# A change to a kernel

A Trainium2 kernel in raw Bass. Each change is traced through the code before it is run; then its result is given, and at the end why.

## The inputs

The reference program's inputs, by name, type and shape:

~~~text
L0_attn_x: float32 [4, 512, 128]
L0_attn_Wqa: float32 [128, 64]
L0_attn_Wqb: float32 [64, 128]
L0_attn_Wkva: float32 [128, 32]
L0_attn_Wkvb: float32 [32, 64]
L0_attn_Wout: float32 [128, 128]
L0_attn_bout: float32 [128]
L0_ffn_wi: float32 [512, 128]
L0_ffn_bi: float32 [512]
L0_ffn_wo: float32 [128, 512]
L0_ffn_bo: float32 [128]
L0_ffn_lora_A: float32 [8, 16, 128]
L0_ffn_lora_B: float32 [8, 512, 16]
L0_ffn_gate_w: float32 [8, 128]
L0_ffn_gate_b: float32 [8]
~~~

## The kernel

This version passes the check below. Parts that the changes do not touch are left out, as marked.

~~~python
from contextlib import ExitStack
import concourse.bass as bass
from concourse import mybir
ALU = mybir.AluOpType
ACT = mybir.ActivationFunctionType
AX = mybir.AxisListType
F32 = mybir.dt.float32
BF16 = mybir.dt.bfloat16
P = 128
LN_EPS = 1e-5
MASKED = -1e30
# ... lines 12 to 23 stand in the diff
    if k < 3:
        return 1, 2 * (k - 1), 2, 2 * P
# ... lines 26 to 34 left out
def bass_preln_attention_moe_lora(nc: bass.Bass, x, w_q, w_kv, w_big, rows, tables, y):
    B, _, T, E = x.shape
    S = T * P
    D = 8
    H = E // D
    G = 4
    HG = H // G
    HK = H + G
    QL = w_q.shape[0]
    KVL = w_kv.shape[0]
    NE = 8
    R = P // NE
    FC = 4
    QKV = (HK + G) * D
    SCALE = float(D) ** -0.5
    assert S == 512 and E == P and HG == 4 and T == 4
    with ExitStack() as ctx:
        def sb(name, shape, dt=F32):
            return ctx.enter_context(nc.sbuf_tensor(name, shape, dt))
        def sem(name):
            return ctx.enter_context(nc.semaphore(name))
# ... lines 56 to 68 left out
        tab_sb = sb("tab_sb", [P, 2 * T * D + NE])
        cos_t = tab_sb[:, 0:T * D].rearrange("p (t o d) -> p t o d", t=T, o=1)
        sin_t = tab_sb[:, T * D:2 * T * D].rearrange("p (t o d) -> p t o d", t=T, o=1)
# ... lines 72 to 75 left out
        ident_f = sb("ident_f", [P, P])
        ident_b = sb("ident_b", [P, P], BF16)
        mask_b = sb("mask_b", [P, HG, P], BF16)
        neg_half = sb("neg_half", [P, T])
        x_sb = sb("x_sb", [P, T, E])
        st1 = sb("st1", [P, T, 6])
        mv1 = sb("mv1", [P, T, 2])
        ve1 = sb("ve1", [P, T])
        rstd1 = sb("rstd1", [P, T])
        xn1 = sb("xn1", [P, T, E])
        xn1_t = sb("xn1_t", [P, S])
        raw = sb("raw", [P, T, QKV])
        rot_a = sb("rot_a", [P, T, HK, D])
        rot_b = sb("rot_b", [P, T, HK, D])
        rq = sb("rq", [P, T * H, D])
        rk = sb("rk", [P, T * G, D])
        rest_q = sb("rest_q", [P, T * H, D])
        rest_k = sb("rest_k", [P, T * G, D])
        q_parts = sb("q_parts", [P, T * H, SLOTS * D], BF16)
        k_parts = sb("k_parts", [P, T * G, 2, SLOTS * D], BF16)
        q_t = sb("q_t", [P, G, 2, S], BF16)
        k_t = sb("k_t", [P, G, 2, S], BF16)
        v_aug = sb("v_aug", [P, T, G, 32])
# ... lines 99 to 109 left out
        x1 = sb("x1", [P, T, E])
        st2 = sb("st2", [P, T, 6])
        mv2 = sb("mv2", [P, T, 2])
        ve2 = sb("ve2", [P, T])
        rstd2 = sb("rstd2", [P, T])
        xn2 = sb("xn2", [P, T, E])
        xn2_t = sb("xn2_t", [P, S])
        logit = sb("logit", [P, T, NE])
# ... lines 118 to 124 left out
        gate = sb("gate", [P, T])
        tie = sb("tie", [P, T, NE])
        tmax = sb("tmax", [P, T])
        hot1 = sb("hot1", [P, T, NE])
        hot2 = sb("hot2", [P, T, NE])
        hot_d = sb("hot_d", [P, T, NE])
        u1 = sb("u1", [P, T, NE, R])
        ud = sb("ud", [P, T, NE, R])
        u1_t = sb("u1_t", [P, S])
        ud_t = sb("ud_t", [P, S])
        relu1 = sb("relu1", [P, FC, S])
        hid = sb("hid", [P, FC, S])
        ffn = sb("ffn", [P, T, E])
        gated = sb("gated", [P, T, E])
        y_sb = sb("y_sb", [P, T, E])
        max_ps = ctx.enter_context(nc.psum_tensor("max_ps", [P, 2, S], F32))
        sc_ps = ctx.enter_context(nc.psum_tensor("sc_ps", [P, 2, S], F32))
        pv_ps = ctx.enter_context(nc.psum_tensor("pv_ps", [P, S], F32))
        a_ps = ctx.enter_context(nc.psum_tensor("a_ps", [P, S], F32))
# ... lines 144 to 154 stand in the diff
        const_done = sem("const_done")
        a_full = sem("a_full")
# ... lines 157 to 159 left out
        logit_read = sem("logit_read")
# ... lines 161 to 168 left out
        stats1 = sem("stats1")
        rstd1_done = sem("rstd1_done")
        xn1_done = sem("xn1_done")
        xn1t_done = sem("xn1t_done")
        raw_done = sem("raw_done")
        rope_done = sem("rope_done")
        v_done = sem("v_done")
        parts_done = sem("parts_done")
        qt_done = sem("qt_done")
        kt_done = sem("kt_done")
# ... lines 179 to 183 left out
        stats2 = sem("stats2")
        rstd2_done = sem("rstd2_done")
# ... lines 186 to 189 left out
        u_done = sem("u_done")
        ut_done = sem("ut_done")
        relu_done = sem("relu_done")
        hid_done = sem("hid_done")
        ffn_done = sem("ffn_done")
        y_done = sem("y_done")
        c_prep = sem("c_prep")
        c_max = sem("c_max")
        c_att = sem("c_att")
        c_ffn = sem("c_ffn")
        c_pool = sem("c_pool")
        c_pool2 = sem("c_pool2")
        HEAD_START = [(stats2, 1), (hid_done, FC), (ffn_done, 1), (y_done, 1), (y_out, 16)]
        block = ctx.enter_context(nc.Block())
        def a_jobs(first, last):
            jobs = []
            for g in range(G):
                if not (last and g >= 2):
# ... lines 208 to 219 stand in the diff
            if isinstance(b, int) and b < 0:
                return PRO_JOBS.index((name, g))
            if isinstance(b, int) and b == B:
                return (len(PRO_JOBS) + len(a_jobs(True, False)) + (B - 2) * len(a_jobs(False, False))
                        + len(a_jobs(False, True)))
            first, last = isinstance(b, int) and b == 0, isinstance(b, int) and b == B - 1
# ... lines 226 to 256 left out
        def f_previous(b, name):
# ... lines 258 to 262 left out
            if before[0] == "c":
                if before[-1] == "+":
# ... lines 265 to 271 stand in the diff
                eng.wait_ge(semaphore, value)
        def wait_apart(eng, semaphore, value):
# ... lines 274 to 285 stand in the diff
                wait_from(sp, xn1_done, b)
                sp.dma_start(x_sb[:, :, :], x[b]).then_inc(x_in, 16)
            def load_residual(b):
                wait_from(sp, bias_added, b)
                sp.dma_start(x_res[:, :, :], x[b]).then_inc(xres_in, 16)
            def max_rows(n, g):
                sp.wait_ge(maxt_done, n + 1)
                for c in range(2):
                    r = 64 * c + MAX_ROW
                    sp.dma_start(q_t[r:r + 3, g, :, :], max_t[3 * c:3 * c + 3, :, :]).then_inc(max_rows_in, 16)
            def store(b):
                sp.wait_ge(y_done, b + 2)
# ... lines 298 to 314 left out
            sp.wait_ge(y_out, 16 * (B + 1))
        @block.gpsimd
        def _(pool):
            n_setup = 0
            for semaphore, count in HEAD_START:
                pool.sem_inc(semaphore, count)
            def done(ins):
# ... lines 322 to 367 stand in the diff
                v = raw[:, :, HK * D:QKV].rearrange("p t (g d) -> p t g d", d=D)
                nc.gpsimd.tensor_copy(v_aug[:, :, g0:g1, 0:D], v[:, :, g0:g1, :]).then_inc(v_done, 1)
            def clear_later_keys(n, g, k):
# ... lines 371 to 377 left out
                    v = pr[:, u0:u1_, col:col + P]
                nc.gpsimd.affine_select(out=v, in_=v, compare_op=ALU.is_ge, fill=0.0, base=0,
# ... lines 380 to 399 stand in the diff
                    if g == 0 and not first:
                        add_out_bias(b - 1)
                    if g == 0 and not last:
                        rstd1_of(b + 1)
                    clear_later_keys(n, g, 0)
                    if g == 0 and not first:
# ... lines 406 to 423 stand in the diff
            with pool.Fori(1, B - 1) as b:
                step(b)
# ... lines 426 to 432 stand in the diff
                act.wait_ge(a_full, a_index(b, name, g) + 1)
            def xn1_t_copy(b, step):
                a_read(step, "xn1_t")
                nc.scalar.activation(xn1_t[:, :], a_ps[:, :], ACT.Copy).then_inc(xn1t_done, 1)
            def raw_copy(b, step, j):
                a_read(step, "qkv", j)
                if j == 0:
                    wait_from(act, rope_done, b)
                    wait_from(act, v_done, 2 * b)
                nc.scalar.activation(raw[:, 2 * j:2 * j + 2, :],
                                     a_ps[:, 0:2 * QKV].rearrange("p (t c) -> p t c", t=2), ACT.Copy)\
                  .then_inc(raw_done, 1)
            def k_t_copy(n, step, slot, g):
                a_read(step, "k_t", slot)
                wait_from(act, sc_full, EXP_UNITS * (n - 3))
                nc.scalar.activation(k_t[0:64, g, 0, :], a_bf[0:64, 0:S], ACT.Copy)
                nc.scalar.activation(k_t[64:P, g, 1, :], a_bf[64:P, 0:S], ACT.Copy).then_inc(kt_done, 1)
            def max_t_copy(n, step, slot):
                a_read(step, "max_t", slot)
                wait_from(act, max_rows_in, 32 * n)
                nc.scalar.activation(max_t[:, :, :], a_bf[0:6, :].rearrange("p (a q) -> p a q", a=2), ACT.Copy)\
                  .then_inc(maxt_done, 1)
# ... lines 455 to 464 left out
            def f_copy(b, name, out, ready):
                bank, k = f_use(b, name)
                act.wait_ge(f_full[bank], k + 1)
                nc.scalar.activation(out[:, :], f_ps[:, bank, :], ACT.Copy).then_inc(ready, 1)
            def router_exp(b):
                act.wait_ge(logit_done, b + 1)
                nc.scalar.activation(ex[:, :, :], logit[:, :, :], ACT.Exp).then_inc(ex_done, 1)
            def relu(b, c):
                bank, k = f_use(b, f"c{c}")
                act.wait_ge(f_full[bank], k + 1)
                act.wait_ge(hid_done, FC * (b + 1))
# ... lines 476 to 490 stand in the diff
            def step(b, first=False, last=False):
# ... lines 492 to 523 stand in the diff
            step(B - 1, last=True)
            o_copy(4 * B - 1)
            for g in range(G):
                for p in range(NPOS):
                    ffn_task(B - 1, g, p)
        @block.vector
        def _(dve):
            def norm_stats(xs, st, mv, chain, k, ready):
                for t in range(T):
                    last = nc.vector.bn_stats(st[:, t, :], xs[:, t, :])
                last.then_inc(chain, 1)
                wait_apart(dve, chain, k)
                for t in range(T):
                    last = nc.vector.bn_aggr(mv[:, t, :], st[:, t, :])
                last.then_inc(ready, 1)
            def normalise(xs, mv, rs, out, ready):
                for t in range(T):
                    last = nc.vector.tensor_scalar(out[:, t, :], xs[:, t, :], mv[:, t, 0:1], rs[:, t:t + 1],
# ... lines 542 to 594 stand in the diff
                nc.vector.tensor_copy(q_t[:, g, :, :].rearrange("p a q -> p (a q)"), a_bf[:, :])\
                  .then_inc(qt_done, 1)
            def max_unit(n, g, k):
                t, h0, nh, width = max_place(k)
                dve.wait_ge(max_full, MAX_UNITS * n + k + 1)
                if k == 0:
                    wait_from(dve, max_parts_done, n)
                src = max_ps[:, (g + k) % 2, 0:nh * width].rearrange("p (h k) -> p h k", h=nh)
                nc.vector.tensor_reduce(neg_max[:, t, h0:h0 + nh], src, AX.X, ALU.max, negate=True)\
                  .then_inc(max_done, 1)
            def split_max(n):
# ... lines 606 to 616 left out
            def normalise_att(n, b, step, slot, g):
# ... lines 618 to 623 left out
                nc.vector.tensor_tensor(att[:, :, HG * g:HG * g + HG, :], v[:, :, :, 0:D],
                                        rcp[:, :, :].rearrange("p t (h o) -> p t h o", o=1)
                                        .to_broadcast([P, T, HG, D]), ALU.mult).then_inc(att_done, 1)
            FFN_CHAIN = 14
            def residual(b):
                bank, k = f_use(b, "x1")
                dve.wait_ge(f_full[bank], k + 1)
                dve.wait_ge(bias_added, b + 1)
# ... lines 632 to 637 stand in the diff
                dve.wait_ge(rstd2_done, b + 1)
                normalise(x1, mv2, rstd2, xn2, xn2_done)
# ... lines 640 to 653 stand in the diff
                                            gate_b_row.rearrange("p (o e) -> p o e", o=1).to_broadcast([P, T, NE]),
                                            ALU.add).then_inc(logit_read, 1)
                    dve.wait_ge(logit_read, b + 1)
# ... lines 657 to 663 stand in the diff
                    nc.vector.reciprocal(ersum[:, :], esum[:, :])
# ... lines 665 to 689 stand in the diff
                nc.vector.scalar_tensor_tensor(out=hid[:, c, :], in0=f_ps[:, bank, :], scalar=neg_bi[:, c:c + 1],
                                               in1=relu1[:, c, :], op0=ALU.max, op1=ALU.add).then_inc(hid_done, 1)
# ... lines 692 to 754 stand in the diff
            step(B - 1, last=True)
            normalise_att(4 * B - 1, B - 1, B, 0, 3)
            for g in range(G):
# ... lines 758 to 760 left out
        def _(pe):
            def a_write(step, name, g=0):
                wait_from(pe, *a_previous(step, name, g))
            def xn1_transpose(b, step):
                a_write(step, "xn1_t")
                pe.wait_ge(xn1_done, b + 1)
                for t in range(T):
                    last = nc.tensor.transpose(a_ps[:, t * P:(t + 1) * P], xn1[:, t, :], ident_f[:, :])
                last.then_inc(a_full, 1)
            def project(b, step, j):
                a_write(step, "qkv", j)
                pe.wait_ge(xn1t_done, b + 1)
                for i in range(2):
                    t = 2 * j + i
                    last = nc.tensor.matmul(a_ps[:, i * QKV:(i + 1) * QKV], xn1_t[:, t * P:(t + 1) * P], wqkv[:, :],
                                            start=True, stop=True)
                last.then_inc(a_full, 1)
# ... lines 778 to 786 left out
            def k_transpose(b, step, slot, g):
                a_write(step, "k_t", slot)
                for t in range(T):
                    last = nc.tensor.transpose(a_bf[:, t * P:(t + 1) * P],
                                               k_parts[:, t * G + g, :, :].rearrange("p e r -> p (e r)"), ident_b[:, :])
                last.then_inc(a_full, 1)
# ... lines 793 to 845 left out
            def f_transpose(b, name, src, ready, value):
                bank = f_write(b, name)
                pe.wait_ge(ready, value)
                for t in range(T):
                    last = nc.tensor.transpose(f_ps[:, bank, t * P:(t + 1) * P], src(t), ident_f[:, :])
                last.then_inc(f_full[bank], 1)
# ... lines 852 to 858 left out
            def first_expert(b, c):
                bank = f_write(b, f"c{c}")
                nc.tensor.matmul(f_ps[:, bank, :], wi_t[:, c, :], xn2_t[:, :], start=True, stop=False, skip_group_check=True)
                pe.wait_ge(ut_done, 2 * b + 1)
                nc.tensor.matmul(f_ps[:, bank, :], lb_t[:, c, :], u1_t[:, :], start=False, stop=False,
                                 skip_group_check=True).then_inc(f_full[bank], 1)
            def second_expert(b, c):
                bank = f_write(b, f"c{c}+")
                pe.wait_ge(ut_done, 2 * b + 2)
                nc.tensor.matmul(f_ps[:, bank, :], lb_t[:, c, :], ud_t[:, :], start=False, stop=True,
                                 skip_group_check=True).then_inc(f_full[bank], 1)
            def down(b, t):
# ... lines 871 to 879 left out
            def ffn_task(b, g, p):
                if (g, p) == (0, 7):
# ... lines 882 to 929 stand in the diff
            nc.tensor.matmul(f_ps[:, 0, 0:P], wq_in[:, 0:P], wq_in[:, P:2 * P], start=True, stop=True)
# ... lines 931 to 951 stand in the diff
                step(b)
            step(B - 1, last=True)
            for k in range(T):
                weigh_values(4 * B - 1, B - 1, G - 1, k)
# ... lines 956 to 959 left out
def kernel(**inputs):
# ... lines 961 to 965 left out
    B, S, E = x.shape
    T = S // P
    G, D = 4, 8
    H = E // D
    NE, R, _ = w["L0_ffn_lora_A"].shape
# ... lines 971 to 1006 left out
~~~

## The check

Each version is built for the chip and then run in the instruction-level simulator with its race detector on. The run must end, and the outputs must be finite and agree with the reference within bounds. A version can fail by a data race, a semaphore race, a deadlock, NaN or inf, wrong values, a read of memory that it has not written, or a refusal by the build. The simulator fills memory that was never written with NaN and refuses most reads of bytes that still belong to an earlier tile.

## Change 1, to the kernel above

~~~diff
--- before.py
+++ after.py
@@ -12,12 +12,19 @@
 SLOTS = 8
 MAX_ROW = 48
 NPOS = 11
-MAX_AT = [(0, 1), (2, 3), (4,), (5, 6), (7,), (8, 9), (10,), (), (), (), ()]
 MAX_UNITS = 11
 EXP_UNITS = 10
-RELU_AT = [(2, 1), (2, 3), (2, 7), (2, 9)]
-HIDDEN_AT = [(2, 4), (2, 6), (2, 10), (3, 1)]
-SETUP = 13
+MAX_LEAD = 5
+FIRST_AT = [(2, 7), (2, 8), (3, 0), (3, 1)]
+RELU_AT = [(2, 7), (2, 8), (3, 0), (3, 1)]
+SECOND_AT = [(2, 9), (2, 10), (3, 3), (3, 4)]
+HIDDEN_AT = [(2, 10), (3, 0), (3, 4), (3, 5)]
+DOWN_AT = [(3, 6), (3, 7), (3, 8), (3, 9)]
+SETUP = 9
+def max_at(n, g, p):
+    if p < MAX_UNITS - MAX_LEAD:
+        return n + 1, (g + 1) % 4, p + MAX_LEAD
+    return n + 2, (g + 2) % 4, p - (MAX_UNITS - MAX_LEAD)
 def max_place(k):
     if k == 0:
         return 0, 0, 4, P
@@ -144,11 +151,13 @@
         f_ps = ctx.enter_context(nc.psum_tensor("f_ps", [P, 2, S], F32))
         a_bf = a_ps[:, :].bitcast(BF16)
         small_in = sem("small_in")
+        tab_in = sem("tab_in")
         big_in = sem("big_in")
         x_in = sem("x_in")
         xres_in = sem("xres_in")
         y_out = sem("y_out")
         setup = sem("setup")
+        cleared = sem("cleared")
         wqkv_ps = sem("wqkv_ps")
         wqkv_done = sem("wqkv_done")
         const_ps = sem("const_ps")
@@ -208,12 +217,10 @@
                     jobs += [("q_t", g), ("k_t", g)]
                 if not (first and g == 0):
                     jobs.append(("out_t", g))
-                if g == 0 and not last:
-                    jobs += [("xn1_t", 0), ("qkv", 0)]
                 if not (last and g == 3):
                     jobs.append(("max_t", g))
                 if g == 0 and not last:
-                    jobs.append(("qkv", 1))
+                    jobs += [("xn1_t", 0), ("qkv", 0), ("qkv", 1)]
             return jobs
         PRO_JOBS = [("xn1_t", 0), ("qkv", 0), ("qkv", 1), ("q_t", 0), ("k_t", 0), ("q_t", 1), ("k_t", 1), ("max_t", 0)]
         def a_index(b, name, g=0):
@@ -265,7 +272,7 @@
                     return hid_done, FC * (b + 1) + int(before[1]) + 1
                 return relu_done, FC * b + int(before[1]) + 1
             return {"att_t": (att_t_done, b + 1), "x1": (x1_done, b + 1), "xn2_t": (xn2t_done, b + 1),
-                    "u": (u_done, b + 1), "logit": (logit_read, b + 1), "u1_t": (ut_done, 2 * b + 1),
+                    "u": (u_done, 2 * b + 2), "logit": (logit_read, b + 1), "u1_t": (ut_done, 2 * b + 1),
                     "ud_t": (ut_done, 2 * b + 2), "ffn": (ffn_done, b + 2)}[before]
         def wait_from(eng, semaphore, value):
             if not (isinstance(value, int) and value <= 0):
@@ -274,12 +281,21 @@
             eng.wait_ge(semaphore, value)
             if not isinstance(value, int):
                 eng.sem_inc(passed, 1)
+        def rotation():
+            both = raw[:, :, 0:HK * D].rearrange("p t (h d) -> p t h d", d=D)
+            h = D // 2
+            return both, [(rot_a[:, :, :, :], both, cos_t.to_broadcast([P, T, HK, D]))], [
+                (rot_b[:, :, :, 0:h], both[:, :, :, h:D], sin_t[:, :, :, 0:h].to_broadcast([P, T, HK, h])),
+                (rot_b[:, :, :, h:D], both[:, :, :, 0:h], sin_t[:, :, :, h:D].to_broadcast([P, T, HK, h]))]
+        def rotation_sums():
+            return [(rq[:, :, :].rearrange("p (t h) d -> p t h d", t=T), rot_a[:, :, 0:H, :], rot_b[:, :, 0:H, :]),
+                    (rk[:, :, :].rearrange("p (t h) d -> p t h d", t=T), rot_a[:, :, H:HK, :], rot_b[:, :, H:HK, :])]
         @block.sync
         def _(sp):
             sp.dma_start(x_sb[:, :, :], x[0]).then_inc(x_in, 16)
             sp.dma_start(wq_in[:, :], w_q).then_inc(small_in, 16)
             sp.dma_start(wkv_in[:, :], w_kv).then_inc(small_in, 16)
-            sp.dma_start(tab_sb[:, :], tables).then_inc(big_in, 16)
+            sp.dma_start(tab_sb[:, :], tables).then_inc(tab_in, 16)
             sp.dma_start(wbig[:, :], w_big).then_inc(big_in, 16)
             sp.dma_start(row_sb[:, :], rows.to_broadcast([P, 2 * E + NE])).then_inc(big_in, 16)
             def load_x(b):
@@ -322,46 +338,36 @@
                 nonlocal n_setup
                 ins.then_inc(setup, 1)
                 n_setup += 1
-            done(nc.gpsimd.memset(ident_f[:, :], 0.0))
-            done(nc.gpsimd.memset(ident_b[:, :], 0.0))
-            done(nc.gpsimd.memset(mask_b[:, :, :], 0.0))
+            for m in (ident_f, ident_b, mask_b):
+                done(nc.gpsimd.memset(m[:], 0.0))
             done(nc.gpsimd.memset(neg_half[:, :], -0.5))
-            done(nc.gpsimd.memset(q_parts[:, :, :], 0.0))
-            done(nc.gpsimd.memset(k_parts[:, :, :, :], 0.0))
-            done(nc.gpsimd.memset(k_t[:, :, :, :], 0.0))
-            done(nc.gpsimd.memset(v_aug[:, :, :, :], 0.0))
-            pool.wait_ge(setup, n_setup)
+            pool.wait_ge(setup, 4)
             for m in (ident_f, ident_b):
                 done(nc.gpsimd.affine_select(out=m[:, :], in_=m[:, :], compare_op=ALU.not_equal, fill=1.0,
                                              base=0, pattern=[[-1, P]], channel_multiplier=1))
             done(nc.gpsimd.affine_select(out=mask_b[:, :, :], in_=mask_b[:, :, :], compare_op=ALU.is_ge, fill=MASKED,
                                          base=0, pattern=[[0, HG], [-1, P]], channel_multiplier=1))
-            done(nc.gpsimd.memset(k_parts[:, :, :, MAX_ROW:MAX_ROW + 3], 1.0))
+            done(nc.gpsimd.memset(v_aug[:, :, :, D + 1:32], 0.0))
             done(nc.gpsimd.memset(v_aug[:, :, :, D:D + 1], 1.0))
-            pool.wait_ge(setup, n_setup)
-            assert n_setup == SETUP
             def rstd(stats, n, var, ve, out, chain, k, ready):
                 wait_apart(pool, stats, n)
                 nc.gpsimd.tensor_scalar(ve[:, :], var[:, :, 1], LN_EPS, None, ALU.add).then_inc(chain, 1)
                 pool.wait_ge(chain, k)
                 nc.gpsimd.tensor_tensor(out[:, :], ve[:, :], neg_half[:, :], ALU.pow).then_inc(ready, 1)
             def rstd1_of(b):
-                rstd(stats1, b + 1, mv1, ve1, rstd1, c_pool, 2 * b + 1, rstd1_done)
-            def rope(b):
+                rstd(stats1, b + 1, mv1, ve1, rstd1, c_pool, 2 * b if not isinstance(b, int) or b else 1, rstd1_done)
+            def rotate_products(b):
                 pool.wait_ge(raw_done, 2 * b + 2)
-                wait_from(pool, parts_done, b)
-                both = raw[:, :, 0:HK * D].rearrange("p t (h d) -> p t h d", d=D)
-                nc.gpsimd.tensor_tensor(rot_a[:, :, :, :], both, cos_t.to_broadcast([P, T, HK, D]), ALU.mult)
-                h = D // 2
-                nc.gpsimd.tensor_tensor(rot_b[:, :, :, 0:h], both[:, :, :, h:D],
-                                        sin_t[:, :, :, 0:h].to_broadcast([P, T, HK, h]), ALU.mult)
-                nc.gpsimd.tensor_tensor(rot_b[:, :, :, h:D], both[:, :, :, 0:h],
-                                        sin_t[:, :, :, h:D].to_broadcast([P, T, HK, h]), ALU.mult).then_inc(c_pool, 1)
-                pool.wait_ge(c_pool, 2 * b + 2)
-                nc.gpsimd.tensor_tensor(rq[:, :, :].rearrange("p (t h) d -> p t h d", t=T), rot_a[:, :, 0:H, :],
-                                        rot_b[:, :, 0:H, :], ALU.add)
-                nc.gpsimd.tensor_tensor(rk[:, :, :].rearrange("p (t h) d -> p t h d", t=T), rot_a[:, :, H:HK, :],
-                                        rot_b[:, :, H:HK, :], ALU.add).then_inc(rope_done, 1)
+                both, a_ops, b_ops = rotation()
+                for out, in0, in1 in a_ops + b_ops:
+                    last = nc.gpsimd.tensor_tensor(out, in0, in1, ALU.mult)
+                last.then_inc(c_pool, 1)
+            def rotate_sums(b):
+                pool.wait_ge(c_pool, 2 * b + 1)
+                pool.wait_ge(parts_done, b)
+                for out, in0, in1 in rotation_sums():
+                    last = nc.gpsimd.tensor_tensor(out, in0, in1, ALU.add)
+                last.then_inc(rope_done, 1)
             def values(b, g0, g1):
                 wait_from(pool, pv_full, 4 * b + g1 - 4)
                 wait_apart(pool, raw_done, 2 * b + 2)
@@ -380,20 +386,13 @@
                                         pattern=[[0, 4], [1, P]], channel_multiplier=-1).then_inc(masked, 1)
             def add_out_bias(b):
                 pool.wait_ge(xres_in, 16 * (b + 1))
+                pool.wait_ge(big_in, 32)
                 pool.wait_ge(stats2, b + 1)
                 nc.gpsimd.tensor_tensor(x_bias[:, :, :], x_res[:, :, :],
                                         bout_row.rearrange("p (o d) -> p o d", o=1).to_broadcast([P, T, E]),
                                         ALU.add).then_inc(bias_added, 1)
-            def finish(b):
-                pool.wait_ge(ffn_done, b + 2)
-                nc.gpsimd.tensor_tensor(gated[:, :, :], ffn[:, :, :],
-                                        gate[:, :].rearrange("p (t o) -> p t o", o=1).to_broadcast([P, T, E]),
-                                        ALU.mult).then_inc(c_pool2, 1)
-                pool.wait_ge(c_pool2, 2 * b + 2)
-                pool.wait_ge(y_out, 16 * (b + 1))
-                nc.gpsimd.tensor_tensor(y_sb[:, :, :], gated[:, :, :], x1[:, :, :], ALU.add).then_inc(y_done, 1)
             def rstd2_of(b):
-                rstd(stats2, b + 2, mv2, ve2, rstd2, c_pool2, 2 * b + 1, rstd2_done)
+                rstd(stats2, b + 2, mv2, ve2, rstd2, c_pool2, b + 1, rstd2_done)
             def step(b, first=False, last=False):
                 for g in range(G):
                     n = 4 * b + g
@@ -406,18 +405,16 @@
                         values(b, 3, 4)
                     clear_later_keys(n, g, 1)
                     clear_later_keys(n, g, 2)
-                    clear_later_keys(n, g, 3)
+                    if g == 0 and not last:
+                        rotate_products(b + 1)
                     if g == 0 and not first:
                         rstd2_of(b - 1)
+                    clear_later_keys(n, g, 3)
                     if g == 0 and not last:
-                        rope(b + 1)
+                        rotate_sums(b + 1)
                     if g == 3 and not last:
                         values(b + 1, 0, 3)
-                    if g == 3 and not first:
-                        finish(b - 1)
-            pool.wait_ge(big_in, 48)
             rstd1_of(0)
-            rope(0)
             values(0, 0, 3)
             values(0, 3, 4)
             step(0, first=True)
@@ -426,7 +423,6 @@
             step(B - 1, last=True)
             add_out_bias(B - 1)
             rstd2_of(B - 1)
-            finish(B - 1)
         @block.scalar
         def _(act):
             def a_read(b, name, g=0):
@@ -476,15 +472,15 @@
                 nc.scalar.activation(relu1[:, c, :], f_ps[:, bank, :], ACT.Relu, bias=bi[:, c:c + 1])\
                   .then_inc(relu_done, 1)
             def ffn_task(b, g, p):
-                if (g, p) == (0, 7):
+                if (g, p) == (0, 8):
                     f_copy(b, "att_t", att_t, att_t_done)
-                if (g, p) == (1, 2):
+                if (g, p) == (1, 6):
                     f_copy(b, "xn2_t", xn2_t, xn2t_done)
-                if (g, p) == (1, 4):
+                if (g, p) == (1, 9):
                     router_exp(b)
-                if (g, p) == (1, 9):
+                if (g, p) == (2, 5):
                     f_copy(b, "u1_t", u1_t, ut_done)
-                if (g, p) == (1, 10):
+                if (g, p) == (2, 6):
                     f_copy(b, "ud_t", ud_t, ut_done)
                 if (g, p) in RELU_AT:
                     relu(b, RELU_AT.index((g, p)))
@@ -492,32 +488,33 @@
                 for g in range(G):
                     n = 4 * b + g
                     for p in range(NPOS):
+                        if p == 8 and not (last and g == 3):
+                            max_t_copy(n + 1, b, g)
                         if p < EXP_UNITS:
                             exp_unit(n, g, p)
-                        if p == 1 and not (last and g >= 2):
-                            k_t_copy(n + 2, b, g, (g + 2) % G)
                         if p == 4 and not (first and g == 0):
                             o_copy(n - 1)
-                        if p == 6 and g == 0 and not last:
-                            xn1_t_copy(b + 1, b)
-                        if p == 7 and g == 0 and not last:
-                            raw_copy(b + 1, b, 0)
-                        if p == 8 and not (last and g == 3):
-                            max_t_copy(n + 1, b, g)
-                        if p == 9 and g == 0 and not last:
-                            raw_copy(b + 1, b, 1)
+                        if p == 4 and not (last and g >= 2):
+                            k_t_copy(n + 2, b, g, (g + 2) % G)
+                        if g == 0 and not last:
+                            if p == 8:
+                                xn1_t_copy(b + 1, b)
+                            if p == 9:
+                                raw_copy(b + 1, b, 0)
+                            if p == 10:
+                                raw_copy(b + 1, b, 1)
                         if not first:
                             ffn_task(b - 1, g, p)
-            act.wait_ge(big_in, 48)
             act.wait_ge(wqkv_ps, 1)
             nc.scalar.activation(wqkv[:, :], f_ps[:, 0, 0:QKV], ACT.Copy).then_inc(wqkv_done, 1)
-            act.wait_ge(setup, SETUP)
+            act.wait_ge(cleared, 1)
             xn1_t_copy(0, -1)
             raw_copy(0, -1, 0)
             raw_copy(0, -1, 1)
             k_t_copy(0, -1, 0, 0)
             k_t_copy(1, -1, 1, 1)
             max_t_copy(0, -1, 0)
+            act.wait_ge(big_in, 32)
             step(0, first=True)
             with act.Fori(1, B - 1) as b:
                 step(b)
@@ -542,53 +539,67 @@
                                                    ALU.subtract, ALU.mult)
                 last.then_inc(ready, 1)
             PREP_CHAIN = 7
+            def prep_count(b):
+                return PREP_CHAIN * b + 1
             def stats1_of(b):
                 dve.wait_ge(x_in, 16 * (b + 1))
-                norm_stats(x_sb, st1, mv1, c_prep, PREP_CHAIN * b + 1, stats1)
+                norm_stats(x_sb, st1, mv1, c_prep, 1 if isinstance(b, int) and b == 0 else prep_count(b) + 1, stats1)
             def normalise1(b):
                 dve.wait_ge(rstd1_done, b + 1)
                 wait_from(dve, xn1t_done, b)
                 normalise(x_sb, mv1, rstd1, xn1, xn1_done)
-            def split(src, rest, parts_of, chain, k):
-                h_out, m_out, l_out, h_one, m_one = parts_of
-                nc.vector.tensor_copy(*h_out).then_inc(chain, 1)
-                dve.wait_ge(chain, k + 1)
-                nc.vector.tensor_tensor(rest, src, h_one, ALU.subtract).then_inc(chain, 1)
-                dve.wait_ge(chain, k + 2)
-                nc.vector.tensor_copy(*m_out).then_inc(chain, 1)
-                dve.wait_ge(chain, k + 3)
-                return nc.vector.tensor_tensor(l_out, rest, m_one, ALU.subtract)
-            def split_q(b):
-                dve.wait_ge(rope_done, b + 1)
-                wait_from(dve, qt_done, 4 * b)
+            def rotate_first():
+                dve.wait_ge(raw_done, 2)
+                dve.wait_ge(tab_in, 16)
+                both, a_ops, b_ops = rotation()
+                for out, in0, in1 in a_ops + b_ops:
+                    last = nc.vector.tensor_tensor(out, in0, in1, ALU.mult)
+                last.then_inc(c_prep, 1)
+                dve.wait_ge(c_prep, 2)
+                for out, in0, in1 in rotation_sums():
+                    last = nc.vector.tensor_tensor(out, in0, in1, ALU.add)
+                last.then_inc(rope_done, 1)
+            def split_q(b, stage):
                 s = q_parts[:, :, :].rearrange("p r (s d) -> p r s d", d=D)
-                n = T * H
-                q3 = rq[:, :, :].rearrange("p r (o d) -> p r o d", o=1)
-                r3 = rest_q[:, :, :].rearrange("p r (o d) -> p r o d", o=1)
-                split(rq[:, :, :], rest_q[:, :, :],
-                      ((s[:, :, 0:3, :], q3.to_broadcast([P, n, 3, D])),
-                       (s[:, :, 3:6:2, :], r3.to_broadcast([P, n, 2, D])),
-                       s[:, :, 4, :], s[:, :, 0, :], s[:, :, 3, :]), c_prep, PREP_CHAIN * b + 1)
-            def split_k(b):
-                wait_from(dve, kt_done, 4 * b)
-                n = T * G
+                k = prep_count(b) + 1
+                if stage == 0:
+                    dve.wait_ge(rope_done, b + 1)
+                    wait_from(dve, qt_done, 4 * b)
+                    nc.vector.tensor_copy(s[:, :, 0:3, :], rq[:, :, :].rearrange("p r (o d) -> p r o d", o=1)
+                                          .to_broadcast([P, T * H, 3, D])).then_inc(c_prep, 1)
+                if stage == 1:
+                    dve.wait_ge(c_prep, k + 1)
+                    nc.vector.tensor_tensor(rest_q[:, :, :], rq[:, :, :], s[:, :, 0, :], ALU.subtract).then_inc(c_prep, 1)
+                if stage == 2:
+                    dve.wait_ge(c_prep, k + 3)
+                    nc.vector.tensor_copy(s[:, :, 3:6:2, :], rest_q[:, :, :].rearrange("p r (o d) -> p r o d", o=1)
+                                          .to_broadcast([P, T * H, 2, D])).then_inc(c_prep, 1)
+                if stage == 3:
+                    dve.wait_ge(c_prep, k + 5)
+                    nc.vector.tensor_tensor(s[:, :, 4, :], rest_q[:, :, :], s[:, :, 3, :], ALU.subtract)
+            def split_k(b, stage):
                 s = k_parts[:, :, :, :].rearrange("p r e (s d) -> p r e s d", d=D)
-                k3 = rk[:, :, :].rearrange("p r (o d) -> p r o d", o=1)
-                r3 = rest_k[:, :, :].rearrange("p r (o d) -> p r o d", o=1)
-                k = PREP_CHAIN * b + 4
-                for e in range(2):
-                    last = nc.vector.tensor_copy(s[:, :, e, 2:5, :], k3.to_broadcast([P, n, 3, D]))
-                last.then_inc(c_prep, 1)
-                dve.wait_ge(c_prep, k + 1)
-                nc.vector.tensor_tensor(rest_k[:, :, :], rk[:, :, :], s[:, :, 0, 2, :], ALU.subtract).then_inc(c_prep, 1)
-                dve.wait_ge(c_prep, k + 2)
-                for e in range(2):
-                    last = nc.vector.tensor_copy(s[:, :, e, 0:6:5, :], r3.to_broadcast([P, n, 2, D]))
-                last.then_inc(c_prep, 1)
-                dve.wait_ge(c_prep, k + 3)
-                for e in range(2):
-                    last = nc.vector.tensor_tensor(s[:, :, e, 1, :], rest_k[:, :, :], s[:, :, e, 0, :], ALU.subtract)
-                last.then_inc(parts_done, 1)
+                k = prep_count(b) + 1
+                if stage == 0:
+                    wait_from(dve, kt_done, 4 * b)
+                    for e in range(2):
+                        last = nc.vector.tensor_copy(s[:, :, e, 2:5, :], rk[:, :, :].rearrange("p r (o d) -> p r o d", o=1)
+                                                     .to_broadcast([P, T * G, 3, D]))
+                    last.then_inc(c_prep, 1)
+                if stage == 1:
+                    dve.wait_ge(c_prep, k + 2)
+                    nc.vector.tensor_tensor(rest_k[:, :, :], rk[:, :, :], s[:, :, 0, 2, :], ALU.subtract).then_inc(c_prep, 1)
+                if stage == 2:
+                    dve.wait_ge(c_prep, k + 4)
+                    for e in range(2):
+                        last = nc.vector.tensor_copy(s[:, :, e, 0:6:5, :], rest_k[:, :, :].rearrange("p r (o d) -> p r o d", o=1)
+                                                     .to_broadcast([P, T * G, 2, D]))
+                    last.then_inc(c_prep, 1)
+                if stage == 3:
+                    dve.wait_ge(c_prep, k + 6)
+                    for e in range(2):
+                        last = nc.vector.tensor_tensor(s[:, :, e, 1, :], rest_k[:, :, :], s[:, :, e, 0, :], ALU.subtract)
+                    last.then_inc(parts_done, 1)
             def q_t_copy(n, step, slot, g):
                 dve.wait_ge(a_full, a_index(step, "q_t", slot) + 1)
                 wait_from(dve, sc_full, EXP_UNITS * (n - 3))
@@ -632,6 +643,7 @@
                 dve.wait_ge(y_done, b + 1)
                 nc.vector.tensor_tensor(x1[:, :, :], f_ps[:, bank, :].rearrange("p (t d) -> p t d", t=T),
                                         x_bias[:, :, :], ALU.add).then_inc(x1_done, 1)
+            def stats2_of(b):
                 dve.wait_ge(x1_done, b + 1)
                 norm_stats(x1, st2, mv2, c_ffn, FFN_CHAIN * b + 1, stats2)
             def normalise2(b):
@@ -640,14 +652,14 @@
             def over(a):
                 return a[:, :].rearrange("p (t o) -> p t o", o=1).to_broadcast([P, T, NE])
             def router(b, stage):
-                chain = FFN_CHAIN * b + stage
+                linked = FFN_CHAIN * b + 1 + (0, 1, 5, 9, 13, 13)[stage]
                 def link(ins):
-                    nonlocal chain
+                    nonlocal linked
                     ins.then_inc(c_ffn, 1)
-                    chain = chain + 1
-                    dve.wait_ge(c_ffn, chain)
+                    linked = linked + 1
+                    dve.wait_ge(c_ffn, linked)
                 rank = rank_row.rearrange("p (o e) -> p o e", o=1).to_broadcast([P, T, NE])
-                if stage == 1:
+                if stage == 0:
                     bank, k = f_use(b, "logit")
                     dve.wait_ge(f_full[bank], k + 1)
                     nc.vector.tensor_tensor(logit[:, :, :], f_ps[:, bank, 0:T * NE].rearrange("p (t e) -> p t e", t=T),
@@ -657,7 +669,7 @@
                     link(nc.vector.tensor_reduce(lmax[:, :], logit[:, :, :], AX.X, ALU.max))
                     nc.vector.tensor_tensor(logit[:, :, :], logit[:, :, :], over(lmax), ALU.subtract)\
                       .then_inc(logit_done, 1)
-                if stage == 2:
+                if stage == 1:
                     dve.wait_ge(ex_done, b + 1)
                     nc.vector.tensor_reduce(esum[:, :], ex[:, :, :], AX.X, ALU.add)
                     link(nc.vector.tensor_reduce(top1[:, :], ex[:, :, :], AX.X, ALU.max))
@@ -665,25 +677,26 @@
                     link(nc.vector.tensor_tensor(tie[:, :, :], ex[:, :, :], over(top1), ALU.is_equal))
                     link(nc.vector.tensor_tensor(tie[:, :, :], tie[:, :, :], rank, ALU.mult))
                     link(nc.vector.tensor_reduce(tmax[:, :], tie[:, :, :], AX.X, ALU.max))
+                if stage == 2:
                     link(nc.vector.tensor_tensor(hot1[:, :, :], tie[:, :, :], over(tmax), ALU.is_equal))
                     link(nc.vector.scalar_tensor_tensor(out=ex[:, :, :], in0=hot1[:, :, :], scalar=-2.0,
                                                         in1=ex[:, :, :], op0=ALU.mult, op1=ALU.add))
                     link(nc.vector.tensor_reduce(top2[:, :], ex[:, :, :], AX.X, ALU.max))
                     link(nc.vector.tensor_tensor(tie[:, :, :], ex[:, :, :], over(top2), ALU.is_equal))
+                if stage == 3:
                     nc.vector.tensor_tensor(tsum[:, :], top1[:, :], top2[:, :], ALU.add)
                     link(nc.vector.tensor_tensor(tie[:, :, :], tie[:, :, :], rank, ALU.mult))
                     link(nc.vector.tensor_reduce(tmax[:, :], tie[:, :, :], AX.X, ALU.max))
-                    dve.wait_ge(y_done, b + 1)
                     nc.vector.tensor_tensor(gate[:, :], tsum[:, :], ersum[:, :], ALU.mult)
                     link(nc.vector.tensor_tensor(hot2[:, :, :], tie[:, :, :], over(tmax), ALU.is_equal))
                     link(nc.vector.tensor_tensor(hot_d[:, :, :], hot2[:, :, :], hot1[:, :, :], ALU.subtract))
+                if stage >= 4:
                     bank, k = f_use(b, "u")
                     dve.wait_ge(f_full[bank], k + 1)
-                    u = f_ps[:, bank, :].rearrange("p (t e r) -> p t e r", t=T, e=NE)
-                    for hot, out in ((hot1, u1), (hot_d, ud)):
-                        last = nc.vector.tensor_tensor(out[:, :, :, :], u, hot[:, :, :].rearrange("p t (e o) -> p t e o", o=1)
-                                                       .to_broadcast([P, T, NE, R]), ALU.mult)
-                    last.then_inc(u_done, 1)
+                    out, hot = ((u1, hot1), (ud, hot_d))[stage - 4]
+                    nc.vector.tensor_tensor(out[:, :, :, :], f_ps[:, bank, :].rearrange("p (t e r) -> p t e r", t=T, e=NE),
+                                            hot[:, :, :].rearrange("p t (e o) -> p t e o", o=1)
+                                            .to_broadcast([P, T, NE, R]), ALU.mult).then_inc(u_done, 1)
             def hidden(b, c):
                 bank, k = f_use(b, f"c{c}+")
                 dve.wait_ge(f_full[bank], k + 1)
@@ -692,63 +705,79 @@
             def ffn_out(b):
                 bank, k = f_use(b, "ffn")
                 dve.wait_ge(f_full[bank], k + 1)
-                dve.wait_ge(y_done, b + 1)
                 nc.vector.tensor_tensor(ffn[:, :, :], f_ps[:, bank, :].rearrange("p (t d) -> p t d", t=T),
                                         out_const[:, :].rearrange("p (o d) -> p o d", o=1).to_broadcast([P, T, E]),
                                         ALU.add).then_inc(ffn_done, 1)
+                dve.wait_ge(ffn_done, b + 2)
+                dve.wait_ge(y_out, 16 * (b + 1))
+                for t in range(T):
+                    last = nc.vector.scalar_tensor_tensor(out=y_sb[:, t, :], in0=ffn[:, t, :], scalar=gate[:, t:t + 1],
+                                                          in1=x1[:, t, :], op0=ALU.mult, op1=ALU.add)
+                last.then_inc(y_done, 1)
             def ffn_task(b, g, p):
-                if (g, p) == (0, 9):
+                if (g, p) == (0, 10):
                     residual(b)
                 if (g, p) == (1, 0):
+                    stats2_of(b)
+                if (g, p) == (1, 4):
                     normalise2(b)
-                if (g, p) == (1, 4):
-                    router(b, 1)
-                if (g, p) == (1, 7):
-                    router(b, 2)
+                if (g, p) in ROUTER_AT:
+                    router(b, ROUTER_AT.index((g, p)))
                 if (g, p) in HIDDEN_AT:
                     hidden(b, HIDDEN_AT.index((g, p)))
-                if (g, p) == (3, 7):
+                if (g, p) == (3, 10):
                     ffn_out(b)
             def step(b, first=False, last=False):
                 for g in range(G):
                     n = 4 * b + g
                     for p in range(NPOS):
-                        if not (last and g == 3):
-                            for k in MAX_AT[p]:
-                                max_unit(n + 1, (g + 1) % G, k)
-                        if p == 0 and not (last and g >= 2):
+                        if p == 6 and not (last and g == 3):
+                            split_max(n + 1)
+                        m, place, k = max_at(n, g, p)
+                        if not (last and (g == 3 or g == 2 and k < MAX_LEAD)):
+                            max_unit(m, place, k)
+                        if p == 1 and not (last and g >= 2):
                             q_t_copy(n + 2, b, g, (g + 2) % G)
-                        if g == 0 and not last:
-                            if p == 2:
+                        if p == 6 and not (first and g == 0):
+                            normalise_att(n - 1, b if g else b - 1, b, g, (g - 1) % G)
+                        if not last:
+                            if (g, p) == (0, 2):
                                 stats1_of(b + 1)
-                            if p == 4:
+                            if (g, p) == (0, 5):
                                 normalise1(b + 1)
-                        if p == 5 and not (first and g == 0):
-                            normalise_att(n - 1, b if g else b - 1, b, g, (g - 1) % G)
-                        if p == 7 and not (last and g == 3):
-                            split_max(n + 1)
-                        if g == 1 and not last:
-                            if p == 9:
-                                split_q(b + 1)
-                            if p == 10:
-                                split_k(b + 1)
+                            if (g, p) in SPLIT_Q_AT:
+                                split_q(b + 1, SPLIT_Q_AT.index((g, p)))
+                            if (g, p) in SPLIT_K_AT:
+                                split_k(b + 1, SPLIT_K_AT.index((g, p)))
                         if not first:
                             ffn_task(b - 1, g, p)
-            dve.wait_ge(setup, SETUP)
-            dve.wait_ge(big_in, 48)
+            ROUTER_AT = [(1, 8), (1, 10), (2, 1), (2, 2), (2, 3), (2, 4)]
+            SPLIT_Q_AT = [(1, 7), (1, 8), (1, 9), (1, 10)]
+            SPLIT_K_AT = [(1, 7), (1, 8), (1, 9), (1, 10)]
+            stats1_of(0)
+            nc.vector.memset(q_parts[:, :, MAX_ROW:], 0.0)
+            nc.vector.memset(k_parts[:, :, :, MAX_ROW:MAX_ROW + 3], 1.0)
+            nc.vector.memset(k_parts[:, :, :, MAX_ROW + 3:], 0.0)
+            nc.vector.memset(k_t[64:P, :, 0, :].bitcast(F32), 0.0)
+            nc.vector.memset(k_t[0:64, :, 1, :].bitcast(F32), 0.0).then_inc(cleared, 1)
+            normalise1(0)
+            rotate_first()
+            for stage in range(4):
+                split_q(0, stage)
+                split_k(0, stage)
+            q_t_copy(0, -1, 0, 0)
+            for k in range(MAX_UNITS):
+                max_unit(0, 0, k)
+                if k == 1:
+                    q_t_copy(1, -1, 1, 1)
+            split_max(0)
+            for k in range(MAX_LEAD):
+                max_unit(1, 1, k)
+            dve.wait_ge(big_in, 32)
             nc.vector.tensor_scalar(neg_bi[:, :], bi, -1.0, None, ALU.mult)
-            stats1_of(0)
-            normalise1(0)
             dve.wait_ge(const_ps, 1)
             nc.vector.scalar_tensor_tensor(out=out_const[:, :], in0=bo_row, scalar=2.0, in1=f_ps[:, 1, 0:E],
                                            op0=ALU.mult, op1=ALU.add).then_inc(const_done, 1)
-            split_q(0)
-            split_k(0)
-            q_t_copy(0, -1, 0, 0)
-            q_t_copy(1, -1, 1, 1)
-            for k in range(MAX_UNITS):
-                max_unit(0, 0, k)
-            split_max(0)
             step(0, first=True)
             with dve.Fori(1, B - 1) as b:
                 step(b)
@@ -882,48 +911,48 @@
                     f_transpose(b, "att_t", lambda t: att[:, t, :, :].rearrange("p h d -> p (h d)"), att_done, 4 * (b + 1))
                 if (g, p) == (0, 9):
                     token_major(b, "x1", att_t, wout, P, att_t_done, b + 1)
-                if (g, p) == (1, 2):
+                if (g, p) == (1, 5):
                     f_transpose(b, "xn2_t", lambda t: xn2[:, t, :], xn2_done, b + 1)
-                if (g, p) == (1, 4):
+                if (g, p) == (1, 7):
                     token_major(b, "logit", xn2_t, gate_t, NE, xn2t_done, b + 1)
                     token_major(b, "u", xn2_t, la_t, P, xn2t_done, b + 1)
-                if (g, p) == (1, 9):
-                    f_transpose(b, "u1_t", lambda t: u1[:, t, :, :].rearrange("p e r -> p (e r)"), u_done, b + 1)
-                if (g, p) == (1, 10):
-                    f_transpose(b, "ud_t", lambda t: ud[:, t, :, :].rearrange("p e r -> p (e r)"), u_done, b + 1)
-                if (g, p) in RELU_AT:
-                    first_expert(b, RELU_AT.index((g, p)))
-                if (g, p) in HIDDEN_AT:
-                    second_expert(b, HIDDEN_AT.index((g, p)))
-                if g == 3 and 3 <= p < 3 + T:
-                    down(b, p - 3)
+                if (g, p) == (2, 5):
+                    f_transpose(b, "u1_t", lambda t: u1[:, t, :, :].rearrange("p e r -> p (e r)"), u_done, 2 * b + 1)
+                if (g, p) == (2, 6):
+                    f_transpose(b, "ud_t", lambda t: ud[:, t, :, :].rearrange("p e r -> p (e r)"), u_done, 2 * b + 2)
+                if (g, p) in FIRST_AT:
+                    first_expert(b, FIRST_AT.index((g, p)))
+                if (g, p) in SECOND_AT:
+                    second_expert(b, SECOND_AT.index((g, p)))
+                if (g, p) in DOWN_AT:
+                    down(b, DOWN_AT.index((g, p)))
             def step(b, first=False, last=False):
                 for g in range(G):
                     n = 4 * b + g
                     for p in range(NPOS):
-                        if not (last and g == 3):
-                            for k in MAX_AT[p]:
-                                max_unit(n + 1, (g + 1) % G, k)
+                        m, place, k = max_at(n, g, p)
+                        if not (last and (g == 3 or g == 2 and k < MAX_LEAD)):
+                            max_unit(m, place, k)
                         if p < EXP_UNITS:
                             exp_unit(n, g, p)
                         if p < T and not (first and g == 0):
                             weigh_values(n - 1, b if g else b - 1, (g - 1) % G, p)
                         if not (last and g >= 2):
-                            if p == 0:
+                            if p == 1:
                                 q_transpose(b + (g >= 2), b, g, (g + 2) % G)
-                            if p == 1:
+                            if p == 3:
                                 k_transpose(b + (g >= 2), b, g, (g + 2) % G)
-                        if g == 0 and not last:
-                            if p == 6:
-                                xn1_transpose(b + 1, b)
-                            if p == 7:
-                                project(b + 1, b, 0)
                         if p == 5 and not (first and g == 0):
                             out_transpose(n - 1, b, g)
-                        if p == 8 and not (last and g == 3):
+                        if p == 7 and not (last and g == 3):
                             max_transpose(n + 1, b, g)
-                        if p == 9 and g == 0 and not last:
-                            project(b + 1, b, 1)
+                        if g == 0 and not last:
+                            if p == 8:
+                                xn1_transpose(b + 1, b)
+                            if p == 9:
+                                project(b + 1, b, 0)
+                            if p == 10:
+                                project(b + 1, b, 1)
                         if not first:
                             ffn_task(b - 1, g, p)
             pe.wait_ge(small_in, 32)
@@ -931,21 +960,27 @@
             nc.tensor.matmul(f_ps[:, 0, P:QKV], wkv_in[:, 0:P], wkv_in[:, P:P + QKV - P], start=True, stop=True)\
               .then_inc(wqkv_ps, 1)
             pe.wait_ge(setup, SETUP)
-            pe.wait_ge(big_in, 48)
+            pe.wait_ge(cleared, 1)
+            xn1_transpose(0, -1)
+            pe.wait_ge(wqkv_done, 1)
+            project(0, -1, 0)
+            project(0, -1, 1)
+            q_transpose(0, -1, 0, 0)
+            k_transpose(0, -1, 0, 0)
+            for k in range(MAX_UNITS):
+                max_unit(0, 0, k)
+                if k == 1:
+                    q_transpose(0, -1, 1, 1)
+                if k == 4:
+                    k_transpose(0, -1, 1, 1)
+            max_transpose(0, -1, 0)
+            for k in range(MAX_LEAD):
+                max_unit(1, 1, k)
+            pe.wait_ge(big_in, 32)
             for c in range(FC):
                 last = nc.tensor.matmul(f_ps[:, 1, 0:E], bi[:, c:c + 1].to_broadcast([P, P]), wo_t[:, c, :],
                                         start=c == 0, stop=c == FC - 1)
             last.then_inc(const_ps, 1)
-            xn1_transpose(0, -1)
-            pe.wait_ge(wqkv_done, 1)
-            project(0, -1, 0)
-            project(0, -1, 1)
-            for g in range(2):
-                q_transpose(0, -1, g, g)
-                k_transpose(0, -1, g, g)
-            for k in range(MAX_UNITS):
-                max_unit(0, 0, k)
-            max_transpose(0, -1, 0)
             pe.wait_ge(const_done, 1)
             step(0, first=True)
             with pe.Fori(1, B - 1) as b:
~~~

### Trace

1. Hunks in order.
 - Constants: MAX_LEAD, FIRST/RELU/SECOND/HIDDEN/DOWN tables, SETUP 9, `max_at`.
 - Semaphores: `tab_in`, `cleared`.
 - `a_jobs`: xn1_t and both qkv jobs now follow max_t.
 - `f_previous`: u released at u_done 2b+2.
 - Shared `rotation`, `rotation_sums`; tables DMA counts on tab_in.
 - Pool: shorter setup, rotation in two parts, `finish` removed, rstd2 earlier.
 - Scalar: k_t, max_t, xn1_t, raw copies moved; waits changed.
 - Vector: first rotation, staged splits, memsets, staged router, final y, max units running ahead.
 - PE: matching reorder and prologue.

2. Setup count. Three memsets and neg_half give 4, matching `pool.wait_ge(setup, 4)`. Two ident selects give 6, the mask 7, two v_aug memsets 9. `pe.wait_ge(setup, SETUP)` with 9 is met. The v_aug memsets cover columns D and D+1:32, while `values` writes 0:D, so nothing overlaps.

3. Are q_parts, k_parts, k_t written everywhere? q slots 0:3, 3, 5, 4 cover columns 0..47, and the memset covers 48..63. k slots 2:5, 0, 5, 1 cover 0..47, with 48:51 ones and 51: zeros. k_t has upper half e=0 and lower half e=1 cleared by Vector, the other halves by `k_t_copy`. The last memset raises `cleared`; Vector is strict FIFO by the Trainium skill's TensorE page. All bytes have a writer.

4. Tables. big_in now totals 32, and every changed wait asks 32. cos/sin are read first by `rotate_first` after `tab_in` 16. Pool's `rotate_products(1)` has no tab wait, but needs raw_done 4, whose `raw_copy` waits rope_done 1, raised by Vector after tab_in. Closed transitively. bout_row has its own `pool.wait_ge(big_in, 32)`; Scalar and PE wait 32 before their first wbig use after the prologue.

5. c_prep. stats1_of(0) makes 1, rotate_first 2. Then k=2: q0→3, k0→4, q1 (waits 3)→5, k1 (waits 4)→6, q2 (waits 5)→7, k2 (waits 6)→8, q3 waits 7, k3 waits 8. For b=1, prep_count is 8, stats waits 9, k=9, ending 15 = prep_count(2). Seven per batch throughout. Each wait covers the needed producer.

6. c_pool. rstd1_of(0) waits 1. For b=1, it waits 2, products make 3, sums wait 3. For b=2 these are 4 and 5. c_pool2 has one increment per batch and waits b+1. Correct.

7. Do products overwrite rot_a while sums still read it, now that the parts_done wait is later? `raw_copy(b+1)` at j=0 waits rope_done b+1, meaning sums of b finished, and products wait for that copy. This also orders Vector's rotation 0 before Pool's rotation 1, and orders the two engines' rope_done increments. rq and rk are guarded by `pool.wait_ge(parts_done, b)`; split_k stage 3 is behind all readers.

8. Max units. Step 0, g=0: p=0..5 gives n=1, k=5..10; p=6..10 gives n=2, k=0..4. The prologue did n=0 whole and n=1, k=0..4. In the last step, g=2 skips k<5 and g=3 skips all. Bank (g+k)%2: unit 10 of g has parity g, unit 0 of g+1 the other, so banks alternate. Place n+2 needs q_t (p=1) and k_t (PE p=3, Scalar p=4), before p=6. `split_max(n+1)` precedes unit 0 of n+2 on Vector and satisfies `max_parts_done` n+2.

9. a_ps order. PE issues q_t p1, k_t p3, out_t p5, max_t p7, xn1_t p8, qkv p9 and p10, as in `a_jobs`. Prologue order equals PRO_JOBS, with q_t1 after unit 1 and k_t1 after unit 4. The body of `a_previous` is left out.

10. Deadlock at Pool g=0: `rstd2_of(b-1)` blocks before clear k=3 until Vector's (1,0) stats2. That needs residual at (0,10), x1 on PE (0,9), att_t on Scalar (0,8), normalise_att on Vector (0,6). PE needs mask k=3 only for `weigh_values` at (1,3), after its (1,0) max unit. No cycle. `rotate_products` likewise needs PE and Scalar only through (0,10). Split at (1,7) needs rotate_sums, which follows clear 3, whose exp units belong to g=0; kt_done 4(b+1) is supplied by Scalar at (1,4).

11. FFN chain. Stats gives 14b+1; links per stage are 1, 4, 4, 4, offsets 0, 1, 5, 9, 13. The total is 14 = FFN_CHAIN. Slots: stats2 (1,0), rstd2, normalise2 (1,4), PE (1,5), copy (1,6), logit (1,7), router (1,8), exp (1,9), stage 1 (1,10). u stages (2,3) and (2,4) precede transposes at (2,5) and (2,6), which wait 2b+1 and 2b+2. u's bank is released only after both reads.

12. Experts: first c0, c1; second c0, c1; first c2, c3 after hidden c0, c1 at (2,10), (3,0). The order equals the former one. down runs (3,6) to (3,9), after hidden (3,5); ffn_out is at (3,10).

13. Removed `finish`. Its waits ffn_done b+2 and y_out 16(b+1) reappear in `ffn_out`. gate is written before the linked hot2 on the same queue, so its completion is covered by that link's wait. x1 and gate are overwritten only after residual's `y_done` b+1. The head start y_done 1 is awaited by residual(0) before Vector's first increment, so increments are ordered. The gate pointer scalar is [P,1] fp32, legal.

14. The riskiest access is Pool's early write of rot_a, closed by `wait_from(act, rope_done, b)`. Sync's step order, `a_previous` and PE's max_unit are not printed. The counts and orders traced all close; the forecast is a pass.

Verdict before the run: it passes the check (chance of passing: 83 in 100).

### Result

The version passed the check.

## Why change 1 passed

A near version deadlocked:

~~~text
DeadlockException: Deadlock detected!
simulate(): machine quiescent with 55 timeline(s) still parked — deadlock:
  core 0 I-1075: parked on SemWait { wait: SyncWait { sync_type: semaphore, id: 153, ant_name: Some("c_prep"), wait_mode: sem_ge_imm, wait_value: Some(6), wait_reg: None }, receive_overhead_ns: 7 }
  core 0 I-175: parked on SemWait { wait: SyncWait { sync_type: semaphore, id: 126, ant_name: Some("stats1"), wait_mode: sem_ge_imm, wait_value: Some(2), wait_reg: None }, receive_overhead_ns: 35 }
[cut]
~~~

From that version to this one:

~~~diff
--- before.py
+++ after.py
@@ -572,13 +572,13 @@
                     nc.vector.tensor_tensor(rest_q[:, :, :], rq[:, :, :], s[:, :, 0, :], ALU.subtract).then_inc(c_prep, 1)
                 if stage == 2:
-                    dve.wait_ge(c_prep, k + 2)
+                    dve.wait_ge(c_prep, k + 3)
                     nc.vector.tensor_copy(s[:, :, 3:6:2, :], rest_q[:, :, :].rearrange("p r (o d) -> p r o d", o=1)
                                           .to_broadcast([P, T * H, 2, D])).then_inc(c_prep, 1)
                 if stage == 3:
-                    dve.wait_ge(c_prep, k + 3)
+                    dve.wait_ge(c_prep, k + 5)
                     nc.vector.tensor_tensor(s[:, :, 4, :], rest_q[:, :, :], s[:, :, 3, :], ALU.subtract)
             def split_k(b, stage):
                 s = k_parts[:, :, :, :].rearrange("p r e (s d) -> p r e s d", d=D)
-                k = prep_count(b) + 4
+                k = prep_count(b) + 1
                 if stage == 0:
                     wait_from(dve, kt_done, 4 * b)
@@ -588,8 +588,8 @@
                     last.then_inc(c_prep, 1)
                 if stage == 1:
-                    dve.wait_ge(c_prep, k + 1)
+                    dve.wait_ge(c_prep, k + 2)
                     nc.vector.tensor_tensor(rest_k[:, :, :], rk[:, :, :], s[:, :, 0, 2, :], ALU.subtract).then_inc(c_prep, 1)
                 if stage == 2:
-                    dve.wait_ge(c_prep, k + 2)
+                    dve.wait_ge(c_prep, k + 4)
                     for e in range(2):
                         last = nc.vector.tensor_copy(s[:, :, e, 0:6:5, :], rest_k[:, :, :].rearrange("p r (o d) -> p r o d", o=1)
@@ -597,5 +597,5 @@
                     last.then_inc(c_prep, 1)
                 if stage == 3:
-                    dve.wait_ge(c_prep, k + 3)
+                    dve.wait_ge(c_prep, k + 6)
                     for e in range(2):
                         last = nc.vector.tensor_tensor(s[:, :, e, 1, :], rest_k[:, :, :], s[:, :, e, 0, :], ALU.subtract)
~~~

The place most likely to break is the `c_prep` chain, because the staged splits now interleave: `split_q(0, stage)` and `split_k(0, stage)` alternate, so each wait must count the other's increments.

In this version k is 2 for both. `stats1_of(0)` gives 1, `rotate_first` 2, q0 3, k0 4, q1 5, k1 6, q2 7, k2 8. Each wait (q1 3, k1 4, q2 5, k2 6, q3 7, k3 8) names the increment of the instruction whose result it reads.

The near version kept counts for a serial q-then-k order: `k = prep_count(b) + 4` makes k 5, so k1 waits for 6. Ahead of it on the Vector queue stand only increments up to q1, which is 5; the sixth would come from k1 itself. I-1075, parked on `c_prep` at 6, fits that. I-175, parked on `stats1` at 2, is likely Pool's `rstd1_of(1)`, since Vector never reaches `stats1_of(1)`.

The near version's q2 wait of 4 was also too low, as q1 raises 5; not run, since the deadlock comes first. The deciding rule, that a wait on a semaphore raised only by its own queue needs increments issued before it on that queue, comes from the code; the message shows its breach.

On a chip. No chip run of this version is shown, and a pass in the simulator leaves that open.

The trace in hindsight. Step 5 decided it: it counts every `c_prep` value and wait of the interleaved chain, the lines that the near version has wrong. One phrase there is false: "Seven per batch throughout". Batch 0 raises eight (one for stats, one in `rotate_first`, six in the splits), and seven holds from batch 1, where 9 to 15 are raised. `prep_count(b)`, 7b + 1, allows for it, and the step's own values are right.

Step 9 rests on `a_previous`, left out as it says; step 10 also leans on PE and Pool bodies not printed in full. The result settles those orders for the simulated run.

To carry over. When two serial chains that share one counting semaphore are interleaved on one queue, recount every wait against the increments issued before it in the new order: too high a value blocks the queue, too low a one leaves the producer unawaited.
